# A change to a kernel

A Trainium2 kernel in raw Bass. Each change is traced through the code before it is run; then its result is given, and at the end why.

## The inputs

From the reference program:

~~~python
kernel_name = 'mk_seq_postln_d2_jaxref_r8_070d94'
~~~

The reference program's inputs, by name, type and shape:

~~~text
L0_attn_x: float32 [1, 2048, 128]
L0_attn_Wq: float32 [128, 1024]
L0_attn_Wk: float32 [128, 1024]
L0_attn_Wv: float32 [128, 1024]
L0_attn_Wo: float32 [1024, 128]
L0_attn_bo: float32 [128]
L0_ffn_W1: float32 [512, 128]
L0_ffn_b1: float32 [512]
L0_ffn_W2: float32 [128, 512]
L0_ffn_b2: float32 [128]
L1_attn_qkv_w: float32 [192, 128]
L1_attn_qkv_alpha: float32 [192, 1]
L1_attn_bias_q: float32 [1, 16, 1, 1]
L1_attn_bias_k: float32 [1, 16, 1, 1]
L1_attn_q_alpha: float32 [1, 16, 1, 1]
L1_attn_q_zp: float32 [1, 16, 1, 1]
L1_attn_k_alpha: float32 [1, 16, 1, 1]
L1_attn_k_zp: float32 [1, 16, 1, 1]
L1_attn_v_alpha: float32 [1, 16, 1, 1]
L1_attn_v_zp: float32 [1, 16, 1, 1]
L1_attn_attn_alpha: float32 [1, 16, 1, 1]
L1_attn_attn_zp: float32 [1, 16, 1, 1]
L1_attn_proj_w: float32 [128, 64]
L1_attn_proj_b: float32 [128]
L1_attn_proj_alpha: float32 [128, 1]
L1_ffn_Wg: float32 [128, 16]
L1_ffn_bg: float32 [16]
L1_ffn_W1: float32 [16, 128, 512]
L1_ffn_b1: float32 [16, 512]
L1_ffn_W2: float32 [16, 512, 128]
L1_ffn_b2: float32 [16, 128]
~~~

## The kernel

This version passes the check below. Parts that the changes do not touch are left out, as marked.

~~~python
from contextlib import ExitStack
import numpy as np
import concourse.bass as bass
from concourse import mybir
F32 = mybir.dt.float32
F16 = mybir.dt.float16
BF16 = mybir.dt.bfloat16
I32 = mybir.dt.int32
U32 = mybir.dt.uint32
ALU = mybir.AluOpType
ACT = mybir.ActivationFunctionType
AX = mybir.AxisListType.X
P = 128
S = 2048
D = 128
TILES = S // P
HEADS = 16
HD = 64
PAIRS = HEADS // 2
GROUPS = TILES // 4
RAW_MASK = -8e9
EXP_SCALE = 1.0 / 8.0
VW = 2 * HD + 1
VSTRIDE = VW + 1
ACC = 256
# ... lines 26 to 32 left out
        self.last = pair == 2 * group + 1
# ... lines 34 to 38 left out
NU = len(UNITS)
BODY = 2 * NU
# ... lines 41 to 75 left out
JOBS_PER_TRIP = 2 * sum(len(p) for p in PLAN)
# ... lines 77 to 80 left out
        self.before = index // 2 + (0 if trip is None else trip * (JOBS_PER_TRIP // 2))
        self.head = head
        self.side = head % 2
        self.kind = what[0]
# ... lines 85 to 101 left out
        steps, head, back = range(NU, BODY), 2, JOBS_PER_TRIP // 2
    else:
        steps, back = range(BODY), 0
# ... lines 105 to 110 left out
        def keep(name, shape, dt=F32):
            return kept.enter_context(nc.sbuf_tensor(name, shape, dt))
        def sb(name, shape, dt=F32):
            return ctx.enter_context(nc.sbuf_tensor(name, shape, dt))
        self.psum = kept.enter_context(nc.psum_tensor("psum", [P, 8, 512], F32))
        self.x = keep("x", [P, TILES, D])
        self.heads_out = keep("heads_out", [P, TILES, HEADS * HD])
        self.ident = keep("ident", [P, P])
# ... lines 119 to 150 left out
def setup(nc, m, ins, early, sem):
    wraw = [m.heads_out[:, t, :] for t in range(3)]
    loaded, consts, turned, ready = sem("loaded"), sem("consts"), sem("turned"), sem("ready")
    x_loaded = sem("x_loaded")
    cast, moved = sem("cast"), sem("moved")
    with nc.Block() as block:
# ... lines 157 to 167 left out
        def _(pool):
# ... lines 169 to 172 left out
            pool.affine_select(out=m.ident[:], in_=m.ident[:], compare_op=ALU.not_equal, fill=1.0,
                               base=0, pattern=[[-1, P]], channel_multiplier=1).then_inc(consts, 1)
            pool.affine_select(out=m.mask_ik[:], in_=m.mask_ik[:], compare_op=ALU.is_ge, fill=RAW_MASK,
                               base=0, pattern=[[-1, P]], channel_multiplier=1).then_inc(consts, 1)
            pool.affine_select(out=m.mask_ki[:], in_=m.mask_ki[:], compare_op=ALU.is_ge, fill=RAW_MASK,
                               base=0, pattern=[[1, P]], channel_multiplier=-1).then_inc(consts, 1)
# ... lines 179 to 221 left out
def attention(nc, m, sem):
# ... lines 223 to 229 left out
    exp_done = sem("exp_done")
# ... lines 231 to 241 left out
    with nc.Block() as block:
        @block.tensor
        def _(pe):
            def run(job):
                full, free = bank_full[job.bank], bank_free[job.bank]
# ... lines 247 to 288 left out
            def scores(trip, s):
# ... lines 290 to 294 left out
                if u.first:
                    job, back = shift_job(trip, head, u.group)
# ... lines 297 to 339 left out
        def _(act):
            def run(job):
                full, free = bank_full[job.bank], bank_free[job.bank]
                src = m.bank[job.bank]
# ... lines 344 to 369 left out
            def copy_acc(trip, s):
# ... lines 371 to 374 left out
                for b in range(2):
                    src = m.acc[b].rearrange("p (t n) -> p t n", n=ACC)[:, :, 0:VW]
# ... lines 377 to 393 left out
        def _(dve):
            def run(job):
                full, free = bank_full[job.bank], bank_free[job.bank]
                src = m.bank[job.bank]
# ... lines 398 to 472 left out
        def _(sp):
            def spread(heads, side):
                hi, lo = m.kq_hi, m.kq_lo
                for dst, src in ((m.k_hh[side][0:HD, :], hi[0:HD, :]), (m.q_hl[side][0:HD, :], hi[HD:P, :]),
                                 (m.k_hh[side][HD:P, :], hi[0:HD, :]), (m.q_hl[side][HD:P, :], lo[HD:P, :]),
                                 (m.k_l1[side][0:HD, :], lo[0:HD, :]), (m.q_hm[side][0:HD, :], hi[HD:P, :])):
                    sp.dma_start(dst, src).then_inc(kq_spread, 16)
            last = [j for j in jobs_of(None, None) if j.kind == "kq"][-2:]
            for j in last:
                sp.wait_ge(bank_free[j.bank], j.before + 1)
            spread(0, 0)
            with sp.Fori(0, PAIRS) as trip:
                for head in range(2):
                    for j in [j for j in jobs_of(trip, head * NU + LAST_KQ) if j.kind == "kq"]:
                        sp.wait_ge(bank_free[j.bank], j.before + 1)
                    spread(None, (head + 1) % 2)
ROUND = 12582912.0
EPS = 1e-5
FF = 512
FT = FF // P
Q1 = 64
H1 = 4
# ... lines 495 to 500 stand in the diff
          "L1_attn_q_zp", "L1_attn_k_zp", "L1_attn_v_zp", "L1_attn_attn_alpha", "L1_attn_attn_zp"]
BQ, BK, QA, KA, VA, QZ, KZ, VZ, AA, AZ = range(10)
class Chain:
    def __init__(self, engine, sem, base=0):
        self.engine, self.sem, self.base, self.count = engine, sem, base, 0
    def mark(self, instruction):
        instruction.then_inc(self.sem, 1)
        self.count += 1
    def wait(self):
        self.engine.wait_ge(self.sem, self.base + self.count)
    def step(self, instruction):
        self.mark(instruction)
        self.wait()
def moments(dve, c, stats, mv):
    c.mark(dve.tensor_tensor(mv[:, :, 0:2], stats[:, :, 1:3], stats[:, :, 4:6], ALU.add))
    c.step(dve.tensor_tensor(mv[:, :, 2:3], stats[:, :, 1:2], stats[:, :, 4:5], ALU.subtract))
    c.step(dve.scalar_tensor_tensor(mv[:, :, 3:4], mv[:, :, 2:3], 0.25, mv[:, :, 2:3], ALU.mult, ALU.mult))
    c.mark(dve.tensor_scalar(mv[:, :, 0:1], mv[:, :, 0:1], 0.5, None, ALU.mult))
    c.step(dve.scalar_tensor_tensor(mv[:, :, 1:2], mv[:, :, 1:2], 1.0 / D, mv[:, :, 3:4], ALU.mult, ALU.add))
class Tail:
    def __init__(self, nc, m, ctx):
        def sb(name, shape, dt=F32):
            return ctx.enter_context(nc.sbuf_tensor(name, shape, dt))
        self.nc = nc
        self.ew1 = sb("ew1", [P, SLOTS, FF])
        self.ew2 = sb("ew2", [P, SLOTS, FT, D])
        self.eb2 = sb("eb2", [P, EXPERTS, D])
        self.x2 = sb("x2", [P, TILES, D])
# ... lines 529 to 535 left out
        self.y1 = m.x
        self.free = m.heads_out[:].rearrange("p t n -> p (t n)")
# ... lines 538 to 540 left out
        self.pb_b = sb("pb_b", [P, D])
        self.bg_b = sb("bg_b", [P, EXPERTS])
# ... lines 543 to 545 left out
        self.sb = lambda name, shape, dt=F32: ctx.enter_context(self.nc.sbuf_tensor(name, shape, dt))
def load_expert(queue, t, ins, e):
    s = e % SLOTS
    queue.dma_start(t.ew1[:, s, :], ins["L1_ffn_W1"][e, :, :]).then_inc(t.w_loaded[s], 16)
    queue.dma_start(t.ew2[:, s, :, :], ins["L1_ffn_W2"][e, :, :].rearrange("(f p) n -> p f n", p=P))\
        .then_inc(t.w_loaded[s], 16)
def layer0_rest(nc, m, t, ins, early, sem):
    sb = t.sb
# ... lines 554 to 559 left out
    qkv = sb("qkv", [Q1, 3, D])
    qkv_a = sb("qkv_a", [Q1, 3, 1])
    qkv_ia = sb("qkv_ia", [Q1, 3, 1])
    qkv_q = sb("qkv_q", [Q1, 3, D], F16)
# ... lines 564 to 566 left out
    rounded = sb("rounded", [P, FF])
# ... lines 568 to 571 left out
    stats = sb("stats", [P, 4, 6])
    mv = sb("mv", [P, 4, 4])
    rstd = sb("rstd", [P, 4])
    dev = sb("dev", [P, 4])
# ... lines 576 to 589 left out
    loaded = sem("r_loaded")
    bo_loaded, b2_loaded, qkv_loaded = sem("bo_loaded"), sem("b2_loaded"), sem("qkv_loaded")
    xb_done = sem("xb_done")
    wo_hi_done, wo_lo_done = sem("wo_hi_done"), sem("wo_lo_done")
    sums_made, sums_added = sem("sums_made"), sem("sums_added")
# ... lines 595 to 601 stand in the diff
    ot_lo_first, ot_lo_done = sem("ot_lo_first"), sem("ot_lo_done")
    y_done, y_read = sem("y_done"), sem("y_read")
    def pair(name):
        return [sem(f"{name}0"), sem(f"{name}1")]
    dev_asked, dev_done = pair("dev_asked"), pair("dev_done")
# ... lines 607 to 611 left out
    up_lo_done, down_done = sem("up_lo_done"), sem("down_done")
    chain = sem("r_chain")
# ... lines 614 to 619 left out
    with nc.Block() as block:
        @block.sync
        def _(sp):
            with nc.allow_non_contiguous_dma("small parameters, once"):
                sp.dma_start(t.bo_b[:], ins["L0_attn_bo"].partition_broadcast(P)).then_inc(bo_loaded, 16)
                sp.dma_start(qkv[:], ins["L1_attn_qkv_w"].rearrange("(a p) n -> p a n", p=Q1)).then_inc(qkv_loaded, 16)
# ... lines 626 to 641 left out
        def _(pe):
# ... lines 643 to 687 left out
            def up_product(g, f):
                if f == 0:
                    pe.wait_ge(xt_done[0], g + 1)
                if f >= 2:
                    pe.wait_ge(up_done, g * FT + f - 1)
# ... lines 693 to 695 left out
            def down_product(g):
                pe.wait_ge(up_lo_done, (g + 1) * FT)
# ... lines 698 to 702 left out
                last.then_inc(down_done, 1)
# ... lines 704 to 712 left out
            pe.wait_ge(quantised, 1)
            for f in range(FT):
                pe.transpose(halves(up_bank[0])[:, f * P:(f + 1) * P], w1q[:, f * P:(f + 1) * P], m.ident16[:])
                last = pe.transpose(halves(up_bank[1])[:, f * P:(f + 1) * P], w2q[:, f * P:(f + 1) * P], m.ident16[:])
# ... lines 717 to 723 stand in the diff
            def step(g):
                ffn, norm, projection = g >= 0, g + 1 < GROUPS, g + 2 < GROUPS
                def half(j):
                    if projection:
                        if j < 8:
                            turn_o(g + 2, j)
                        if j > 1:
                            project(g + 2, j - 2)
                if ffn:
                    up_product(g, 0)
                    up_product(g, 1)
                half(0)
                if ffn:
                    up_product(g, 2)
                half(1)
                if ffn:
                    up_product(g, 3)
                half(2)
                half(3)
                if norm:
                    turn_x(g + 1, 0)
                half(4)
                if g > 0:
                    range_product(g - 1)
                if ffn:
                    if g == 0:
                        pe.wait_ge(w_placed, 2)
                    down_product(g)
                half(5)
                half(6)
                half(7)
                half(8)
                half(9)
                if ffn:
                    turn_x(g, 1)
                else:
                    turn_qkv()
# ... lines 761 to 764 left out
        def _(act):
# ... lines 766 to 779 left out
            def place_x(g, n):
                dst = x1t[g % 2][:] if n == 0 else t.x2t[:, :, g * G:(g + 1) * G]
# ... lines 782 to 793 left out
            def step(g):
                ffn, norm, projection = g >= 0, g + 1 < GROUPS, g + 2 < GROUPS
                def half(j):
                    if projection:
                        high_o(g + 2, j)
                if ffn:
                    relu(g, 0)
                    relu(g, 1)
                half(0)
                if norm:
                    deviation(g + 1, 0)
                if ffn:
                    relu(g, 2)
                half(1)
                if ffn:
                    relu(g, 3)
                if norm:
                    high_x(g + 1, 0)
                half(2)
                half(3)
                if norm:
                    place_x(g + 1, 0)
                half(4)
                half(5)
                if ffn:
                    deviation(g, 1)
                half(6)
                half(7)
                if ffn:
                    high_x(g, 1)
                    place_x(g, 1)
                else:
                    act.wait_ge(w_turned, 2)
                    act.activation(t.wkq1[:], halves(down_bank)[:, 0:3 * Q1], ACT.Copy).then_inc(w_placed, 1)
# ... lines 828 to 830 left out
        def _(dve):
# ... lines 832 to 836 left out
            dve.tensor_reduce(part[:, 1:2], m.ffn_w2[:], AX, ALU.add, apply_absolute_value=True).then_inc(sums_made, 1)
            dve.wait_ge(wo_hi_done, 1)
            dve.tensor_tensor(wo_lo[:], m.wo[:], wo_hi[:], ALU.subtract).then_inc(wo_lo_done, 1)
# ... lines 840 to 842 left out
            dve.reciprocal(inv_gamma[:], gamma[:])
            dve.reciprocal(qkv_ia[:], qkv_a[:]).then_inc(scale_made, 1)
            dve.wait_ge(bo_loaded, 16)
            for j in range(8):
                low_o(dve, 0, j).then_inc(ot_lo_first, 1)
                if j % 2:
# ... lines 849 to 854 stand in the diff
                c.wait()
                moments(dve, c, stats, mv)
                dve.tensor_scalar(rstd[:], mv[:, :, 1], EPS, None, ALU.add).then_inc(dev_asked[n], 1)
                dve.wait_ge(dev_done[n], g + 1)
                c.step(dve.reciprocal(rstd[:], dev[:]))
                for k in range(4):
                    last = dve.tensor_scalar(x[:, k, :], r[n][:, k, :], mv[:, k, 0:1], rstd[:, k:k + 1],
# ... lines 862 to 866 left out
                dve.tensor_tensor(x_lo[n][:], x, x_hi[n][:], ALU.subtract).then_inc(x_lo_done[n], 1)
            def extremes(g):
                dve.wait_ge(range_full, g + 1)
                c.mark(dve.tensor_reduce(t.ext[:, 0, g:g + 1], range_bank, AX, ALU.max))
                dve.tensor_reduce(t.ext[:, 1, g:g + 1], range_bank, AX, ALU.min).then_inc(range_read, 1)
            def step(g):
                if g + 1 < GROUPS:
                    n = g + 1
                    dve.wait_ge(y_done, n + 1)
                    dve.tensor_tensor(r[0][:], y_bank.rearrange("p (a n) -> p a n", n=D), m.x[:, n * 4:n * 4 + 4, :],
                                      ALU.add).then_inc(y_read, 1)
                    dve.wait_ge(y_read, n + 2)
                    norm(n, 0, x1[:])
                    dve.tensor_tensor(x1b[n % 2][:], x1[:], t.b2_b[:].unsqueeze(1).broadcast_to([P, 4, D]), ALU.add)\
                        .then_inc(x1b_done, 1)
                if g > 0:
                    extremes(g - 1)
                if g >= 0:
                    dve.wait_ge(down_done, g + 1)
                    dve.wait_ge(x1b_done, g + 1)
                    c.step(dve.tensor_tensor(r[1][:], down_bank.rearrange("p (a n) -> p a n", n=D), x1b[g % 2][:], ALU.add))
                    norm(g, 1, t.x2[:, g * 4:g * 4 + 4, :])
            dve.wait_ge(xb_done, GROUPS)
# ... lines 890 to 893 left out
            c.wait()
            dve.wait_ge(range_read, GROUPS)
# ... lines 896 to 898 left out
        def _(pool):
            pool.sem_inc(y_read, 1)
            pool.wait_ge(scale_made, 1)
            count = 0
            def step(i):
                nonlocal count
                i.then_inc(rounding, 1)
                count += 1
                pool.wait_ge(rounding, count)
            for k, (w, q) in enumerate(((m.ffn_w1[:].rearrange("p a n -> p (a n)"), w1q), (m.ffn_w2[:], w2q))):
                step(pool.tensor_scalar(rounded[:], w, inv_gamma[:, k:k + 1], ROUND, ALU.mult, ALU.add))
                step(pool.tensor_scalar(rounded[:], rounded[:], -ROUND, 1.0, ALU.add, ALU.min))
                last = pool.tensor_scalar(q[:], rounded[:], -1.0, None, ALU.max)
# ... lines 912 to 927 stand in the diff
            def step_of(g):
                ffn, projection = g >= 0, g + 2 < GROUPS
                def half(j):
                    if projection:
                        low_o(pool, g + 2, j).then_inc(ot_lo_done, 1)
                if ffn:
                    low_up(g, 0)
                    low_up(g, 1)
                half(0)
                if ffn:
                    low_up(g, 2)
                half(1)
                if ffn:
# ... lines 941 to 949 stand in the diff
def attention1_check(nc, m, t, sem):
    sb = t.sb
    v = sb("v_row", [1, 2, P])
# ... lines 953 to 960 stand in the diff
        def _(pe):
            for k in range(2):
                last = turn_rows(pe, m.psum[0:1, 4, k * P:(k + 1) * P], t.ext1[:, k:k + 1], m.ident[:])
            last.then_inc(full, 1)
        @block.vector
        def _(dve):
            c = Chain(dve, chain)
# ... lines 968 to 989 left out
            dve.tensor_scalar(small[:, 1, :], small[:, 0, :], -SCALE1, None, ALU.mult).then_inc(asked, 1)
# ... lines 991 to 993 left out
            c.step(dve.tensor_scalar(small[:, 4, :], t.row[:, AZ, :], ROUND, -ROUND, ALU.add, ALU.add))
            c.mark(dve.tensor_scalar(small[:, 5, :], small[:, 4, :], -128.0, None, ALU.is_ge))
            c.mark(dve.tensor_scalar(small[:, 6, :], small[:, 4, :], 127.0, None, ALU.is_le))
            c.wait()
            c.step(dve.tensor_tensor(small[:, 3, :], small[:, 3, :], small[:, 5, :], ALU.mult))
            c.step(dve.tensor_tensor(small[:, 3, :], small[:, 3, :], small[:, 6, :], ALU.mult))
            c.step(dve.tensor_reduce(small[:, 7, 0:1], small[:, 3, :], AX, ALU.min))
# ... lines 1001 to 1012 stand in the diff
            act.activation(small[:, 2, :], small[:, 1, :], ACT.Exp).then_inc(expd, 1)
def attention1_general(nc, m, t, sem):
    sb = t.sb
    qt = t.free[0:Q1, 0:3 * S].rearrange("p (a n) -> p a n", n=S)
# ... lines 1017 to 1035 left out
    pe_done, dve_done, act_done, pool_done = sem("g_pe"), sem("g_dve"), sem("g_act"), sem("g_pool")
# ... lines 1037 to 1041 left out
    with nc.Block() as block:
        @block.gpsimd
        def _(pool):
            taken = pool.value_load(t.bad[0:1, 0:1], min_val=0, max_val=1)
            with pool.If(taken):
                pool.memset(seln[:], 1.0).then_inc(pool_done, 1)
                pool.wait_ge(pool_done, 1)
                pool.affine_select(out=sel[:], in_=seln[:], compare_op=ALU.is_ge, fill=0.0, base=0,
                                   pattern=[[-H1, HEADS]], channel_multiplier=1).then_inc(pool_done, 1)
                pool.wait_ge(pool_done, 2)
                pool.affine_select(out=sel[:], in_=sel[:], compare_op=ALU.is_ge, fill=0.0, base=H1 - 1,
                                   pattern=[[H1, HEADS]], channel_multiplier=-1).then_inc(pool_done, 1)
# ... lines 1054 to 1113 left out
        def _(dve):
            taken = dve.value_load(t.bad[0:1, 0:1], min_val=0, max_val=1)
            with dve.If(taken):
# ... lines 1117 to 1159 left out
                with dve.Fori(0, HEADS) as h:
                    with dve.Fori(0, TILES) as i:
# ... lines 1162 to 1167 left out
                        dve.wait_ge(pe_done, p0 + 1)
                        c.step(dve.tensor_reduce(nmax[:], flat(0), AX, ALU.max, negate=True))
                        dve.wait_ge(act_done, h * TILES + i + 1)
# ... lines 1171 to 1175 left out
                        dve.wait_ge(pe_done, p0 + 2)
                        c.step(dve.tensor_copy(at[:], flat(4)))
                        dve.wait_ge(pe_done, p0 + 3)
# ... lines 1179 to 1181 left out
                with dve.Fori(0, TILES) as i:
                    p0 = HEADS * TILES * PE1 + PE0 + i * PE2
                    c = Chain(dve, dve_done, HEADS * TILES * DVE1 + DVE0 + i * DVE2)
                    c.step(dve.tensor_copy(oi[:], o1[:, bass.ds(i, 1), :].rearrange("p a n -> p (a n)")))
                    dve.wait_ge(pe_done, p0 + 1)
                    c.step(dve.tensor_copy(ot[:], m.psum[0:Q1, 0, 0:P]))
# ... lines 1188 to 1212 stand in the diff
    lm = sb("e_lm", [P, TILES, EXPERTS])
    ex = sb("e_ex", [P, TILES, EXPERTS])
    top = sb("e_top", [P, TILES, 8])
    topi = sb("e_topi", [P, TILES, 8], U32)
# ... lines 1217 to 1223 stand in the diff
    pos = sb("e_pos", [P, TILES])
    keep = sb("e_keep", [P, TILES])
# ... lines 1226 to 1306 stand in the diff
                    act.wait_ge(down_full, e - 1)
                for f in range(FT):
# ... lines 1309 to 1348 stand in the diff
                                     xet[:, e * P:(e + 1) * P], start=True, stop=True)
                last.then_inc(up_full, 1)
            def down(e):
                pe.wait_ge(up_done, e + 1)
                if e > 1:
                    pe.wait_ge(down_done, e - 1)
# ... lines 1355 to 1359 left out
            for e in range(1, EXPERTS):
                up(e)
                down(e - 1)
            down(EXPERTS - 1)
# ... lines 1364 to 1418 stand in the diff
          "L1_attn_q_zp", "L1_attn_k_alpha", "L1_attn_k_zp", "L1_attn_v_alpha", "L1_attn_v_zp",
          "L1_attn_attn_alpha", "L1_attn_attn_zp", "L1_attn_proj_w", "L1_attn_proj_b", "L1_attn_proj_alpha",
          "L1_ffn_Wg", "L1_ffn_bg", "L1_ffn_W1", "L1_ffn_b1", "L1_ffn_W2", "L1_ffn_b2"]
def build(nc, ins, out):
    with ExitStack() as kept:
        def sem(name):
            return kept.enter_context(nc.semaphore(name))
        with ExitStack() as ctx:
            m = Memory(nc, kept, ctx)
            early = sem("early")
            setup(nc, m, ins, early, sem)
            attention(nc, m, sem)
        t = Tail(nc, m, kept)
        t.w_loaded = [sem(f"w_loaded{i}") for i in range(SLOTS)]
        for phase in (lambda c: layer0_rest(nc, m, t, ins, early, sem), lambda c: attention1_check(nc, m, t, sem),
                      lambda c: attention1_general(nc, m, t, sem), lambda c: experts(nc, m, t, ins, out, sem)):
# ... lines 1435 to 1437 left out
def kernel(**inputs):
# ... lines 1439 to 1441 left out
    arrays, ins = {}, {}
    for name in INPUTS:
        a = np.ascontiguousarray(inputs[name])
        arrays[f"in_{name}"] = a
        ins[name] = nc.dram_tensor(f"in_{name}", a.shape, mybir.dt.from_np(a.dtype), kind="ExternalInput").ap()
# ... lines 1447 to 1450 left out
~~~

## The check

Each version is built for the chip and then run in the instruction-level simulator with its race detector on. The run must end, and the outputs must be finite and agree with the reference within bounds. A version can fail by a data race, a semaphore race, a deadlock, NaN or inf, wrong values, a read of memory that it has not written, or a refusal by the build. The simulator fills memory that was never written with NaN and refuses most reads of bytes that still belong to an earlier tile.

## Change 1, to the kernel above

~~~diff
--- before.py
+++ after.py
@@ -495,6 +495,8 @@
 SCALE1 = H1 ** -0.5
 EXPERTS = 16
 CAP = S // EXPERTS
+ROW = D + 2
+YE = 4
 SLOTS = 8
 G = 512
 PARAMS = ["L1_attn_bias_q", "L1_attn_bias_k", "L1_attn_q_alpha", "L1_attn_k_alpha", "L1_attn_v_alpha",
@@ -595,7 +597,7 @@
     prep = sem("r_prep")
     scale_made = sem("scale_made")
     rounding = sem("rounding")
-    quantised = sem("quantised")
+    quantised, qkv_quantised = sem("quantised"), sem("qkv_quantised")
     w_turned, w_placed = sem("w_turned"), sem("w_placed")
     o_turned = sem("o_turned")
     ot_hi_done = sem("ot_hi_done")
@@ -717,7 +719,7 @@
             last.then_inc(w_turned, 1)
             pe.wait_ge(w_placed, 1)
             def turn_qkv():
-                pe.wait_ge(quantised, 2)
+                pe.wait_ge(qkv_quantised, 1)
                 for k in range(3):
                     last = pe.transpose(halves(down_bank)[:, k * Q1:(k + 1) * Q1], qkv_q[:, k, :], m.ident16[0:Q1, 0:Q1])
                 last.then_inc(w_turned, 1)
@@ -849,6 +851,11 @@
                     x = m.x[:, j // 2 * 4:j // 2 * 4 + 4, :]
                     dve.tensor_tensor(x, x, t.bo_b[:].unsqueeze(1).broadcast_to([P, 4, D]), ALU.add).then_inc(xb_done, 1)
             c = Chain(dve, chain)
+            for k in range(3):
+                c.mark(dve.tensor_scalar(qkv[:, k, :], qkv[:, k, :], qkv_ia[:, k, :], -8.0, ALU.mult, ALU.max))
+            c.wait()
+            c.step(dve.tensor_scalar(qkv[:], qkv[:], 7.0, ROUND, ALU.min, ALU.add))
+            dve.tensor_scalar(qkv_q[:], qkv[:], -ROUND, None, ALU.add).then_inc(qkv_quantised, 1)
             def norm(g, n, x):
                 for k in range(4):
                     c.mark(dve.bn_stats(stats[:, k, :], r[n][:, k, :]))
@@ -912,16 +919,6 @@
                 if k == 0:
                     step(last)
             last.then_inc(quantised, 1)
-            pool.wait_ge(quantised, 1)
-            def quantise_qkv():
-                for k in range(3):
-                    w = rounded[0:Q1, k * D:(k + 1) * D]
-                    step(pool.tensor_scalar(w, qkv[:, k, :], qkv_ia[:, k, :], -8.0, ALU.mult, ALU.max))
-                    step(pool.tensor_scalar(w, w, 7.0, ROUND, ALU.min, ALU.add))
-                    last = pool.tensor_scalar(qkv_q[:, k, :], w, -ROUND, None, ALU.add)
-                    if k < 2:
-                        step(last)
-                last.then_inc(quantised, 1)
             def low_up(g, f):
                 pool.wait_ge(up_done, g * FT + f + 1)
                 pool.tensor_tensor(up_lo[:, f, :], up[:, f, :], up_hi[:, f, :], ALU.subtract).then_inc(up_lo_done, 1)
@@ -941,9 +938,7 @@
                     low_up(g, 3)
                 for j in range(2, 8):
                     half(j)
-            step_of(-1)
-            quantise_qkv()
-            for g in range(GROUPS):
+            for g in range(-1, GROUPS):
                 step_of(g)
 def turn_rows(pe, out, cols, ident):
     return pe.matmul(out, cols, ident, start=True, stop=True)
@@ -953,8 +948,10 @@
     mag = sb("mag", [1, 3, P])
     small = sb("small", [1, 8, HEADS])
     prm = sb("prm", [1, 8, HEADS])
-    zero_done, t.zeroed = sem("c_zero"), sem("c_zeroed")
-    t.rows_in = nc.dram_tensor("expert_rows", (S, D), F32, kind="Internal").ap()
+    empty = t.free[:, 0:TILES * ROW].rearrange("p (a n) -> p a n", n=ROW)
+    zero_done, filled = sem("c_zero"), sem("c_filled")
+    t.rows_in = nc.dram_tensor("expert_rows", (S, ROW), F32, kind="Internal").ap()
+    t.rows_out = nc.dram_tensor("expert_out", (S, D), F32, kind="Internal").ap()
     full, chain, asked, expd = (sem("c_full"), sem("c_chain"), sem("c_asked"), sem("c_exp"))
     with nc.Block() as block:
         @block.tensor
@@ -1001,12 +998,17 @@
             c.step(dve.tensor_scalar(t.bad[:], small[:, 7, 0:1], -1.0, 1.0, ALU.mult, ALU.add))
         @block.gpsimd
         def _(pool):
+            pool.memset(empty[:, :, 0:D], 0.0).then_inc(zero_done, 1)
+            pool.memset(empty[:, :, D:ROW].bitcast(I32), 2 * S).then_inc(zero_done, 1)
             pool.memset(t.y1[:], 0.0).then_inc(zero_done, 1)
+            pool.tensor_tensor(t.x2[:], t.x2[:], t.pb_b[:].unsqueeze(1).broadcast_to([P, TILES, D]),
+                               ALU.add).then_inc(zero_done, 1)
         @block.sync
         def _(sp):
-            sp.wait_ge(zero_done, 1)
-            sp.dma_start(t.rows_in.rearrange("(e c) d -> c e d", c=P), t.y1[:]).then_inc(t.zeroed, 16)
-            sp.wait_ge(t.zeroed, 16)
+            sp.wait_ge(zero_done, 2)
+            sp.dma_start(t.rows_in.rearrange("(e c) d -> c e d", c=P), empty[:]).then_inc(filled, 16)
+            sp.dma_start(t.rows_out.rearrange("(e c) d -> c e d", c=P), empty[:, :, 0:D]).then_inc(filled, 16)
+            sp.wait_ge(filled, 32)
         @block.scalar
         def _(act):
             act.wait_ge(asked, 1)
@@ -1188,25 +1190,15 @@
                     dve.wait_ge(pe_done, p0 + 2)
                     c.step(dve.tensor_copy(t.y1[:, bass.ds(i, 1), :].rearrange("p a n -> p (a n)"), m.psum[:, 1, 0:D]))
                     assert c.count == DVE2
-def norm_all(dve, c, r, x, stats, mv, var, dev, asked, devd, nth):
-    for k in range(TILES):
-        c.mark(dve.bn_stats(stats[:, k, :], r[:, k, :]))
-    c.wait()
-    moments(dve, c, stats, mv)
-    dve.tensor_scalar(var[:], mv[:, :, 1], EPS, None, ALU.add).then_inc(asked, 1)
-    dve.wait_ge(devd, nth)
-    c.step(dve.reciprocal(var[:], dev[:]))
-    for k in range(TILES):
-        c.mark(dve.tensor_scalar(x[:, k, :], r[:, k, :], mv[:, k, 0:1], var[:, k:k + 1], ALU.subtract, ALU.mult))
-    c.wait()
 def experts(nc, m, t, ins, out, sem):
     sb = t.sb
     r = sb("e_r", [P, TILES, D])
-    x3 = sb("e_x3", [P, TILES, D])
+    x3 = sb("e_x3", [P, TILES, ROW])
     stats = sb("e_stats", [P, TILES, 6])
     mv = sb("e_mv", [P, TILES, 4])
     var = sb("e_var", [P, TILES])
     dev = sb("e_dev", [P, TILES])
+    rstd = sb("e_rstd", [P, TILES])
     wg = sb("e_wg", [P, EXPERTS])
     x3t = t.free[:, 0:S]
     logit = sb("e_logit", [P, TILES, EXPERTS])
@@ -1217,7 +1209,7 @@
     idx = sb("e_idx", [P, TILES])
     iota = sb("e_iota", [P, EXPERTS])
     hot = sb("e_hot", [P, TILES, EXPERTS], BF16)
-    before = sb("e_before", [P, TILES, EXPERTS], BF16)
+    before = sb("e_before", [P, TILES + 1, EXPERTS], BF16)
     tri = sb("e_tri", [P, P], BF16)
     onesb = sb("e_onesb", [P, P], BF16)
     cnt = sb("e_cnt", [P, TILES, EXPERTS])
@@ -1226,81 +1218,95 @@
     gate = sb("e_gate", [P, TILES])
     slot = sb("e_slot", [P, TILES])
     slotu = sb("e_slotu", [P, TILES], U32)
-    xe = t.free[:, S:2 * S].rearrange("p (a n) -> p a n", n=D)
+    xe = sb("e_xe", [P, EXPERTS, ROW])
     xet = sb("e_xet", [P, EXPERTS * CAP])
-    w1 = [t.ew1[:, i, :] for i in range(SLOTS)]
-    w2 = [t.ew2[:, i, :, :] for i in range(SLOTS)]
     b1 = sb("e_b1", [P, EXPERTS, FT])
     b1r = sb("e_b1r", [EXPERTS, FF])
     h = [sb(f"e_h{i}", [P, FT, CAP]) for i in range(2)]
-    ye = [sb(f"e_ye{i}", [P, D]) for i in range(2)]
-    back = t.free[:, 2 * S:3 * S].rearrange("p (a n) -> p a n", n=D)
-    rows_in = t.rows_in
-    rows_out = nc.dram_tensor("expert_out", (S, D), F32, kind="Internal").ap()
-    chain, asked, devd, pe_done, act_done = sem("e_chain"), sem("e_asked"), sem("e_devd"), sem("e_pe"), sem("e_act")
-    loaded, consts, slots = sem("e_loaded"), sem("e_consts"), sem("e_slots")
-    scattered, gathered, turned = sem("e_scattered"), sem("e_gathered"), sem("e_turned")
-    xe_loaded = sem("e_xe")
+    ye = [sb(f"e_ye{i}", [P, D]) for i in range(YE)]
+    back = t.free[:, S:2 * S].rearrange("p (a n) -> p a n", n=D)
+    rows_in, rows_out = t.rows_in, t.rows_out
+    w1 = [t.ew1[:, i, :] for i in range(SLOTS)]
+    w2 = [t.ew2[:, i, :, :] for i in range(SLOTS)]
     w_loaded = t.w_loaded
+    loaded = sem("e_loaded")
+    consts = sem("e_consts")
+    chain = sem("e_chain")
+    asked, dev_done = sem("e_asked"), sem("e_dev_done")
+    x3_ready = sem("e_x3_ready")
+    x3_turned, x3_placed = sem("e_x3_turned"), sem("e_x3_placed")
+    logits_full = sem("e_logits_full")
+    lm_ready, exp_done = sem("e_lm_ready"), sem("e_exp_done")
+    hot_ready, counted = sem("e_hot_ready"), sem("e_counted")
+    slots_ready, scattered = sem("e_slots_ready"), sem("e_scattered")
+    b1_turned, b1_placed = sem("e_b1_turned"), sem("e_b1_placed")
+    xe_loaded = [sem(f"e_xe_loaded{b}") for b in range(4)]
+    xe_turned, xe_placed = sem("e_xe_turned"), sem("e_xe_placed")
     up_full, up_done, down_full, down_done = sem("e_upf"), sem("e_upd"), sem("e_dnf"), sem("e_dnd")
-    y_stored, back_zero, stored, copied = [sem("e_ys0"), sem("e_ys1")], sem("e_bz"), sem("e_stored"), sem("e_copied")
-    x3_ready, hot_ready, stored_ready = sem("e_x3r"), sem("e_hotr"), sem("e_storer")
-    def tile_rows(a):
-        return a.rearrange("(e c) d -> c e d", c=P)
+    y_sent = [sem(f"e_y_sent{i}") for i in range(YE)]
+    back_loaded = [sem(f"e_back_loaded{g}") for g in range(GROUPS)]
+    last_asked, last_dev = sem("e_last_asked"), sem("e_last_dev")
+    out_ready, stored = sem("e_out_ready"), sem("e_stored")
+    def tiles(g):
+        return slice(4 * g, 4 * g + 4)
     with nc.Block() as block:
         @block.sync
         def _(sp):
             sp.dma_start(wg[:], ins["L1_ffn_Wg"]).then_inc(loaded, 16)
             sp.dma_start(b1r[:], ins["L1_ffn_b1"]).then_inc(loaded, 16)
             sp.wait_ge(scattered, 16 * TILES)
-            sp.dma_start(xe[:], tile_rows(rows_in)).then_inc(xe_loaded, 16)
-            for e in range(EXPERTS):
+            for b in range(4):
+                src = rows_in[4 * b * P:(4 * b + 4) * P, :].rearrange("(e c) d -> c e d", c=P)
+                sp.dma_start(xe[:, tiles(b), :], src).then_inc(xe_loaded[b], 16)
+            for e in range(EXPERTS - SLOTS):
                 sp.wait_ge(down_done, e + 1)
-                sp.dma_start(rows_out[e * P:(e + 1) * P, :], ye[e % 2][:]).then_inc(y_stored[e % 2], 16)
-                if e + SLOTS < EXPERTS:
-                    load_expert(sp, t, ins, e + SLOTS)
-            sp.wait_ge(stored_ready, 1)
-            sp.dma_start(out.rearrange("a (t p) d -> p (a t) d", p=P), x3[:]).then_inc(stored, 16)
-            sp.wait_ge(stored, 16)
+                load_expert(sp, t, ins, e + SLOTS)
+            for i in range(YE):
+                sp.wait_ge(y_sent[i], 16 * (EXPERTS // YE))
+            for g in range(GROUPS):
+                src = rows_out[4 * g * P:(4 * g + 4) * P, :].rearrange("(t p) d -> p t d", p=P)
+                sp.dma_start(back[:, tiles(g), :], src).then_inc(back_loaded[g], 16)
+            for g in range(GROUPS):
+                sp.wait_ge(out_ready, g + 1)
+                dst = out[:, 4 * g * P:(4 * g + 4) * P, :].rearrange("a (t p) d -> p (a t) d", p=P)
+                sp.dma_start(dst, r[:, tiles(g), :]).then_inc(stored, 16)
+            sp.wait_ge(stored, 16 * GROUPS)
         @block.gpsimd
         def _(pool):
-            k = 0
-            def step(i):
-                nonlocal k
-                i.then_inc(consts, 1)
-                k += 1
-                pool.wait_ge(consts, k)
-            step(pool.iota(iota[:], [[1, EXPERTS]], base=0, channel_multiplier=0, allow_small_or_imprecise_dtypes=True))
-            step(pool.memset(onesb[:], 1.0))
-            step(pool.affine_select(out=tri[:], in_=onesb[:], compare_op=ALU.is_ge, fill=0.0, base=0,
-                                    pattern=[[1, P]], channel_multiplier=-1))
-            pool.memset(back[:], 0.0).then_inc(back_zero, 1)
-            pool.wait_ge(slots, 1)
-            for k2 in range(TILES):
-                pool.indirect_dma_start(rows_in, bass.IndirectOffsetOnAxis(slotu[:, k2:k2 + 1], 0), x3[:, k2, :], None,
+            pool.iota(x3[:, :, D:D + 1].bitcast(I32), [[P, TILES], [1, 1]], base=0, channel_multiplier=1)\
+                .then_inc(consts, 1)
+            pool.memset(onesb[:], 1.0).then_inc(consts, 1)
+            pool.iota(iota[:], [[1, EXPERTS]], base=0, channel_multiplier=0,
+                      allow_small_or_imprecise_dtypes=True).then_inc(consts, 1)
+            pool.wait_ge(consts, 3)
+            pool.affine_select(out=tri[:], in_=onesb[:], compare_op=ALU.is_ge, fill=0.0, base=0,
+                               pattern=[[1, P]], channel_multiplier=-1).then_inc(consts, 1)
+            pool.wait_ge(consts, 4)
+            for k in range(TILES):
+                pool.wait_ge(slots_ready, k // 4 + 1)
+                pool.indirect_dma_start(rows_in, bass.IndirectOffsetOnAxis(slotu[:, k:k + 1], 0), x3[:, k, :], None,
                                         bounds_check=S - 1, oob_is_err=False).then_inc(scattered, 16)
-            for s in range(2):
-                pool.wait_ge(y_stored[s], 16 * (EXPERTS // 2))
-            pool.wait_ge(back_zero, 1)
-            for k2 in range(TILES):
-                pool.indirect_dma_start(back[:, k2, :], None, rows_out, bass.IndirectOffsetOnAxis(slotu[:, k2:k2 + 1], 0),
-                                        bounds_check=S - 1, oob_is_err=False).then_inc(gathered, 16)
+            for e in range(EXPERTS):
+                pool.wait_ge(down_done, e + 1)
+                pool.indirect_dma_start(rows_out, bass.IndirectOffsetOnAxis(xe[:, e, D:D + 1].bitcast(U32), 0),
+                                        ye[e % YE][:], None, bounds_check=S - 1, oob_is_err=False)\
+                    .then_inc(y_sent[e % YE], 16)
         @block.scalar
         def _(act):
             act.wait_ge(asked, 1)
-            act.activation(dev[:], var[:], ACT.Sqrt).then_inc(devd, 1)
+            act.activation(dev[:], var[:], ACT.Sqrt).then_inc(dev_done, 1)
+            act.wait_ge(b1_turned, 1)
+            act.activation(b1[:].rearrange("p e f -> p f e"), m.psum[:, 6, 0:FT * EXPERTS].rearrange("p (f e) -> p f e", e=EXPERTS),
+                           ACT.Copy).then_inc(b1_placed, 1)
+            for g in range(GROUPS):
+                act.wait_ge(x3_turned, g + 1)
+                act.activation(x3t[:, g * G:(g + 1) * G], m.psum[:, g, :], ACT.Copy).then_inc(x3_placed, 1)
+            act.wait_ge(lm_ready, GROUPS)
+            act.activation(ex[:], lm[:], ACT.Exp).then_inc(exp_done, 1)
             for b in range(4):
-                act.wait_ge(pe_done, b + 1)
-                act.activation(x3t[:, b * G:(b + 1) * G], m.psum[:, b, :], ACT.Copy).then_inc(act_done, 1)
-            act.wait_ge(asked, 2)
-            act.activation(ex[:], lm[:], ACT.Exp).then_inc(devd, 1)
-            for b in range(4):
-                act.wait_ge(turned, b + 1)
-                act.activation(xet[:, b * G:(b + 1) * G], m.psum[:, b, :], ACT.Copy).then_inc(copied, 1)
-            act.wait_ge(turned, 5)
-            act.activation(b1[:].rearrange("p e f -> p f e"), m.psum[:, 4, 0:FT * EXPERTS].rearrange("p (f e) -> p f e", e=EXPERTS),
-                           ACT.Copy).then_inc(copied, 1)
-            act.wait_ge(copied, 5)
+                act.wait_ge(xe_turned, b + 1)
+                act.activation(xet[:, b * G:(b + 1) * G], m.psum[:, b, :], ACT.Copy).then_inc(xe_placed, 1)
+            act.wait_ge(b1_placed, 1)
             for e in range(EXPERTS):
                 act.wait_ge(up_full, e + 1)
                 if e > 1:
@@ -1309,40 +1315,54 @@
                     last = act.activation(h[e % 2][:, f, :], m.psum[:, 4 + e % 2, f * P:(f + 1) * P], ACT.Relu,
                                           bias=b1[:, e, f:f + 1])
                 last.then_inc(up_done, 1)
-            act.wait_ge(asked, 3)
-            act.activation(dev[:], var[:], ACT.Sqrt).then_inc(devd, 1)
+            for g in range(GROUPS):
+                act.wait_ge(last_asked, g + 1)
+                act.activation(dev[:, tiles(g)], var[:, tiles(g)], ACT.Sqrt).then_inc(last_dev, 1)
         @block.tensor
         def _(pe):
-            pe.wait_ge(x3_ready, 1)
+            pe.wait_ge(loaded, 32)
+            for f in range(FT):
+                last = pe.transpose(m.psum[:, 6, f * EXPERTS:(f + 1) * EXPERTS], b1r[:, f * P:(f + 1) * P],
+                                    m.ident[0:EXPERTS, 0:EXPERTS])
+            last.then_inc(b1_turned, 1)
+            def turn(g):
+                pe.wait_ge(x3_ready, g + 1)
+                for k in range(4):
+                    last = pe.transpose(m.psum[:, g, k * P:(k + 1) * P], x3[:, 4 * g + k, 0:D], m.ident[:])
+                last.then_inc(x3_turned, 1)
+            def logits(g):
+                pe.wait_ge(x3_placed, g + 1)
+                for k in range(4 * g, 4 * g + 4):
+                    last = pe.matmul(m.psum[:, 4, k * EXPERTS:(k + 1) * EXPERTS], x3t[:, k * P:(k + 1) * P], wg[:],
+                                     start=True, stop=True)
+                last.then_inc(logits_full, 1)
+            def count(g):
+                pe.wait_ge(hot_ready, g + 1)
+                c = slice(4 * g * EXPERTS, (4 * g + 4) * EXPERTS)
+                pe.matmul(m.psum[:, 5, c], tri[:], hot[:, tiles(g), :].rearrange("p a n -> p (a n)"), start=True, stop=False)
+                pe.matmul(m.psum[:, 5, c], onesb[:], before[:, tiles(g), :].rearrange("p a n -> p (a n)"),
+                          start=False, stop=True).then_inc(counted, 1)
+            pe.wait_ge(consts, 4)
+            turn(0)
+            turn(1)
+            logits(0)
+            for g in range(GROUPS):
+                if g + 2 < GROUPS:
+                    turn(g + 2)
+                if g + 1 < GROUPS:
+                    logits(g + 1)
+                count(g)
             for b in range(4):
+                pe.wait_ge(xe_loaded[b], 16)
                 for k in range(4):
-                    last = pe.transpose(m.psum[:, b, k * P:(k + 1) * P], x3[:, 4 * b + k, :], m.ident[:])
-                last.then_inc(pe_done, 1)
-            pe.wait_ge(loaded, 32)
-            for k in range(TILES):
-                pe.wait_ge(act_done, k // 4 + 1)
-                last = pe.matmul(m.psum[:, 4, k * EXPERTS:(k + 1) * EXPERTS], x3t[:, k * P:(k + 1) * P], wg[:],
-                                 start=True, stop=True)
-            last.then_inc(pe_done, 1)
-            pe.wait_ge(hot_ready, 1)
-            pe.wait_ge(consts, 3)
-            pe.matmul(m.psum[:, 5, 0:TILES * EXPERTS], tri[:], hot[:].rearrange("p a n -> p (a n)"), start=True, stop=False)
-            pe.matmul(m.psum[:, 5, 0:TILES * EXPERTS], onesb[:], before[:].rearrange("p a n -> p (a n)"),
-                      start=False, stop=True).then_inc(pe_done, 1)
-            pe.wait_ge(xe_loaded, 16)
-            for b in range(4):
-                for k in range(4):
-                    last = pe.transpose(m.psum[:, b, k * P:(k + 1) * P], xe[:, 4 * b + k, :], m.ident[:])
-                last.then_inc(turned, 1)
-            pe.wait_ge(slots, 1)
-            for f in range(FT):
-                last = pe.transpose(m.psum[:, 4, f * EXPERTS:(f + 1) * EXPERTS], b1r[:, f * P:(f + 1) * P],
-                                    m.ident[0:EXPERTS, 0:EXPERTS])
-            last.then_inc(turned, 1)
-            pe.wait_ge(copied, 5)
+                    last = pe.transpose(m.psum[:, b, k * P:(k + 1) * P], xe[:, 4 * b + k, 0:D], m.ident[:])
+                last.then_inc(xe_turned, 1)
+            pe.wait_ge(slots_ready, GROUPS)
             def up(e):
                 if e > 1:
                     pe.wait_ge(up_done, e - 1)
+                if e % 4 == 0:
+                    pe.wait_ge(xe_placed, e // 4 + 1)
                 pe.wait_ge(w_loaded[e % SLOTS], 32 * (e // SLOTS + 1))
                 for f in range(FT):
                     last = pe.matmul(m.psum[:, 4 + e % 2, f * P:(f + 1) * P], w1[e % SLOTS][:, f * P:(f + 1) * P],
@@ -1364,55 +1384,97 @@
         @block.vector
         def _(dve):
             c = Chain(dve, chain)
-            c.step(dve.tensor_tensor(r[:], t.x2[:], t.y1[:], ALU.add))
-            c.step(dve.tensor_tensor(r[:], r[:], t.pb_b[:].unsqueeze(1).broadcast_to([P, TILES, D]), ALU.add))
-            norm_all(dve, c, r, x3, stats, mv, var, dev, asked, devd, 1)
-            dve.tensor_copy(pos[:], var[:]).then_inc(x3_ready, 1)
-            dve.wait_ge(pe_done, 5)
-            c.step(dve.tensor_tensor(logit[:], m.psum[:, 4, 0:TILES * EXPERTS].rearrange("p (a n) -> p a n", n=EXPERTS),
-                                     t.bg_b[:].unsqueeze(1).broadcast_to([P, TILES, EXPERTS]), ALU.add))
-            for k in range(TILES):
-                c.mark(dve.max(top[:, k, :], logit[:, k, :]))
-            c.wait()
-            for k in range(TILES):
-                c.mark(dve.max_index(topi[:, k, :], top[:, k, :], logit[:, k, :]))
-            dve.tensor_tensor(lm[:], logit[:], top[:, :, 0:1].broadcast_to([P, TILES, EXPERTS]), ALU.subtract)\
-                .then_inc(asked, 1)
-            c.wait()
-            c.step(dve.tensor_copy(idx[:], topi[:, :, 0]))
-            dve.wait_ge(consts, 3)
-            c.step(dve.tensor_tensor(hot[:], iota[:].unsqueeze(1).broadcast_to([P, TILES, EXPERTS]),
-                                     idx[:].unsqueeze(2).broadcast_to([P, TILES, EXPERTS]), ALU.is_equal))
+            for g in range(GROUPS):
+                c.step(dve.tensor_tensor(r[:, tiles(g), :], t.x2[:, tiles(g), :], t.y1[:, tiles(g), :], ALU.add))
+                for k in range(4 * g, 4 * g + 4):
+                    c.mark(dve.bn_stats(stats[:, k, :], r[:, k, :]))
             c.step(dve.memset(before[:, 0, :], 0.0))
-            for k in range(1, TILES):
-                ins_ = dve.tensor_tensor(before[:, k, :], before[:, k - 1, :], hot[:, k - 1, :], ALU.add)
-                if k < TILES - 1:
-                    c.step(ins_)
-            ins_.then_inc(hot_ready, 1)
-            dve.wait_ge(devd, 2)
+            moments(dve, c, stats, mv)
+            dve.tensor_scalar(var[:], mv[:, :, 1], EPS, None, ALU.add).then_inc(asked, 1)
+            dve.wait_ge(dev_done, 1)
+            c.step(dve.reciprocal(rstd[:], dev[:]))
+            def normed(g):
+                for k in range(4 * g, 4 * g + 4):
+                    last = dve.tensor_scalar(x3[:, k, 0:D], r[:, k, :], mv[:, k, 0:1], rstd[:, k:k + 1],
+                                             ALU.subtract, ALU.mult)
+                last.then_inc(x3_ready, 1)
+            def choose(g):
+                s = tiles(g)
+                dve.wait_ge(logits_full, g + 1)
+                c.step(dve.tensor_tensor(logit[:, s, :], m.psum[:, 4, 4 * g * EXPERTS:(4 * g + 4) * EXPERTS]
+                                         .rearrange("p (a n) -> p a n", n=EXPERTS),
+                                         t.bg_b[:].unsqueeze(1).broadcast_to([P, 4, EXPERTS]), ALU.add))
+                for k in range(4 * g, 4 * g + 4):
+                    c.mark(dve.max(top[:, k, :], logit[:, k, :]))
+                c.wait()
+                for k in range(4 * g, 4 * g + 4):
+                    c.mark(dve.max_index(topi[:, k, :], top[:, k, :], logit[:, k, :]))
+                dve.tensor_tensor(lm[:, s, :], logit[:, s, :], top[:, s, 0:1].broadcast_to([P, 4, EXPERTS]),
+                                  ALU.subtract).then_inc(lm_ready, 1)
+                c.wait()
+                c.step(dve.tensor_copy(idx[:, s], topi[:, s, 0]))
+                c.step(dve.tensor_tensor(hot[:, s, :], iota[:].unsqueeze(1).broadcast_to([P, 4, EXPERTS]),
+                                         idx[:, s].unsqueeze(2).broadcast_to([P, 4, EXPERTS]), ALU.is_equal))
+                for k in range(4 * g + 1, 4 * g + 5):
+                    last = dve.tensor_tensor(before[:, k, :], before[:, k - 1, :], hot[:, k - 1, :], ALU.add)
+                    if k < 4 * g + 4:
+                        c.step(last)
+                last.then_inc(hot_ready, 1)
+                if g + 1 < GROUPS:
+                    dve.wait_ge(hot_ready, g + 1)
+            def place(g):
+                s = tiles(g)
+                dve.wait_ge(counted, g + 1)
+                c.step(dve.tensor_tensor(cnt[:, s, :], m.psum[:, 5, 4 * g * EXPERTS:(4 * g + 4) * EXPERTS]
+                                         .rearrange("p (a n) -> p a n", n=EXPERTS), hot[:, s, :], ALU.mult))
+                c.step(dve.tensor_reduce(pos[:, s], cnt[:, s, :], AX, ALU.add))
+                c.mark(dve.tensor_scalar(keep[:, s], pos[:, s], float(CAP), None, ALU.is_le))
+                c.step(dve.tensor_scalar(slot[:, s], idx[:, s], float(CAP), 2.0 * S - 1.0, ALU.mult, ALU.add))
+                c.step(dve.tensor_tensor(slot[:, s], slot[:, s], pos[:, s], ALU.add))
+                c.step(dve.scalar_tensor_tensor(slot[:, s], keep[:, s], -2.0 * S, slot[:, s], ALU.mult, ALU.add))
+                dve.tensor_copy(slotu[:, s], slot[:, s]).then_inc(slots_ready, 1)
+            dve.wait_ge(consts, 4)
+            normed(0)
+            normed(1)
+            choose(0)
+            for g in range(GROUPS):
+                if g + 2 < GROUPS:
+                    normed(g + 2)
+                if g + 1 < GROUPS:
+                    choose(g + 1)
+                place(g)
+            dve.wait_ge(exp_done, 1)
             c.step(dve.tensor_reduce(gate[:], ex[:], AX, ALU.add))
             c.step(dve.reciprocal(gate[:], gate[:]))
-            dve.wait_ge(pe_done, 6)
-            c.step(dve.tensor_tensor(cnt[:], m.psum[:, 5, 0:TILES * EXPERTS].rearrange("p (a n) -> p a n", n=EXPERTS),
-                                     hot[:], ALU.mult))
-            c.step(dve.tensor_reduce(pos[:], cnt[:], AX, ALU.add))
-            c.step(dve.tensor_scalar(keep[:], pos[:], float(CAP), None, ALU.is_le))
             c.step(dve.tensor_tensor(gate[:], gate[:], keep[:], ALU.mult))
-            c.step(dve.tensor_scalar(slot[:], idx[:], float(CAP), -1.0, ALU.mult, ALU.add))
-            c.step(dve.tensor_tensor(slot[:], slot[:], pos[:], ALU.add))
-            c.step(dve.tensor_scalar(keep[:], keep[:], -2.0 * S, 2.0 * S, ALU.mult, ALU.add))
-            c.step(dve.tensor_tensor(slot[:], slot[:], keep[:], ALU.add))
-            dve.tensor_copy(slotu[:], slot[:]).then_inc(slots, 1)
             for e in range(EXPERTS):
                 dve.wait_ge(down_full, e + 1)
-                if e > 1:
-                    dve.wait_ge(y_stored[e % 2], 16 * (e // 2))
-                dve.tensor_tensor(ye[e % 2][:], m.psum[:, 6 + e % 2, 0:D], t.eb2[:, e, :], ALU.add).then_inc(down_done, 1)
-            dve.wait_ge(gathered, 16 * TILES)
-            c.step(dve.tensor_tensor(back[:], back[:], gate[:].unsqueeze(2).broadcast_to([P, TILES, D]), ALU.mult))
-            c.step(dve.tensor_tensor(r[:], x3[:], back[:], ALU.add))
-            norm_all(dve, c, r, x3, stats, mv, var, dev, asked, devd, 3)
-            dve.tensor_copy(pos[:], var[:]).then_inc(stored_ready, 1)
+                if e >= YE:
+                    dve.wait_ge(y_sent[e % YE], 16 * (e // YE))
+                dve.tensor_tensor(ye[e % YE][:], m.psum[:, 6 + e % 2, 0:D], t.eb2[:, e, :], ALU.add).then_inc(down_done, 1)
+            def last_norm(g):
+                dve.wait_ge(back_loaded[g], 16)
+                for k in range(4 * g, 4 * g + 4):
+                    c.mark(dve.scalar_tensor_tensor(r[:, k, :], back[:, k, :], gate[:, k:k + 1], x3[:, k, 0:D],
+                                                    ALU.mult, ALU.add))
+                c.wait()
+                for k in range(4 * g, 4 * g + 4):
+                    c.mark(dve.bn_stats(stats[:, k, :], r[:, k, :]))
+                c.wait()
+                moments(dve, c, stats[:, tiles(g), :], mv[:, tiles(g), :])
+                dve.tensor_scalar(var[:, tiles(g)], mv[:, tiles(g), 1], EPS, None, ALU.add).then_inc(last_asked, 1)
+            def finish(g):
+                dve.wait_ge(last_dev, g + 1)
+                c.step(dve.reciprocal(rstd[:, tiles(g)], dev[:, tiles(g)]))
+                for k in range(4 * g, 4 * g + 4):
+                    last = dve.tensor_scalar(r[:, k, :], r[:, k, :], mv[:, k, 0:1], rstd[:, k:k + 1],
+                                             ALU.subtract, ALU.mult)
+                last.then_inc(out_ready, 1)
+            last_norm(0)
+            for g in range(GROUPS):
+                if g + 1 < GROUPS:
+                    last_norm(g + 1)
+                finish(g)
 INPUTS = ["L0_attn_x", "L0_attn_Wq", "L0_attn_Wk", "L0_attn_Wv", "L0_attn_Wo", "L0_attn_bo",
           "L0_ffn_W1", "L0_ffn_b1", "L0_ffn_W2", "L0_ffn_b2",
           "L1_attn_qkv_w", "L1_attn_qkv_alpha", "L1_attn_bias_q", "L1_attn_bias_k", "L1_attn_q_alpha",
~~~

### Trace

1. Hunks in order.
- Adds `ROW = D + 2` (130) and `YE = 4`.
- New semaphore `qkv_quantised`; `turn_qkv` waits on it at 1 instead of `quantised` at 2.
- VectorE quantises `qkv` in place into `qkv_q`; GpSimd's `quantise_qkv` and its `quantised` wait are removed.
- `attention1_check`: `empty` [P,16,130] in `t.free`, `rows_in` (S,130), `rows_out` (S,128), semaphore `filled`; GpSimd does three memsets and adds `pb_b` to `t.x2`.
- `norm_all` removed; `x3` becomes [P,16,130]; new `rstd`, `xe` [P,16,130], four `ye`; `before` gains a 17th row; `back` moves to `t.free[:, S:2S]`.
- SP: four `xe` loads, expert reloads, four `back` loads, four stores from `r`.
- GpSimd: token-id iota into `x3` column 128, scatters per group, scatter of `ye` by ids from `xe`.
- ScalarE, TensorE, VectorE: routing pipelined per group over banks 0-3, 4, 5; `b1` moves to bank 6; last norm per group.

2. Is `qkv` loaded and `qkv_ia` ready before the VectorE quantise? `dve.reciprocal(qkv_ia[:], qkv_a[:]).then_inc(scale_made, 1)` is on VectorE itself, and no printed VectorE line waits on `scale_made`; the removed GpSimd version was behind `pool.wait_ge(scale_made, 1)`. The definition of `low_o` and lines 832-836 and 840-842, which may hold the `qkv_loaded` wait and waits that order the reciprocal, are left out. This stays undecided. `quantised` now reaches 1 only, and PE's printed wait is at 1.

3. `attention1_check`. SP waits `zero_done >= 2`; the first two increments come from the two `empty` memsets, which together cover columns 0:130. Both DMAs add 16 to `filled`, and the wait is for the full 32. The `y1` memset and the `x2` add have no printed waiter inside the block; the old `y1` memset was waited on by SP. Whether the block end orders them before `experts` is left open here. Whether a reader of `t.x2` exists in this block lies in lines 968-989, left out.

4. Are all 130 columns of `x3` written before the scatter reads them? The scatter line is `pool.indirect_dma_start(rows_in, ..., x3[:, k, :], ...)`, all 130 columns. Writers under the name `x3`: `normed` writes `x3[:, k, 0:D]` (columns 0-127), and `pool.iota(x3[:, :, D:D + 1].bitcast(I32), ...)` writes column 128. Column 129 (`D+1`) has no writer anywhere; `x3` is a fresh `sb("e_x3", ...)` whose bytes were either never written or belong to an earlier phase's tensor. The first scatter, k = 0, therefore reads unwritten bytes on every schedule. Under the check this is a refused read, whether those bytes belong to an earlier tile or were never written; by the code the word would go only to `rows_in` column 129 and `xe` column 129, which no compute reads. The scatter is issued after `slots_ready >= 1`, at the end of `place(0)`.

5. Bank 4, logits. PE order: `turn(0)`, `turn(1)`, `logits(0)`, then g = 0: `turn(2)`, `logits(1)`, `count(0)`. VectorE order: `normed(0)`, `normed(1)`, `choose(0)`, `normed(2)`, `choose(1)`, `place(0)`. `turn(2)` waits `x3_ready >= 3`, raised by `normed(2)`, which follows `choose(0)`'s `c.step` on the read of columns 0:64. So `logits(1)` writes columns 64:128 after that read finished.

6. Next trip. PE g = 1: `turn(3)` waits `x3_ready >= 4`; VectorE reaches `normed(3)` after `choose(1)` and `place(0)`. Before that, `count(0)` waits `hot_ready >= 1`. `logits(2)` thus follows `choose(1)`'s read. PE g = 2: no `turn`; `logits(3)` waits only `x3_placed >= 4`, and the preceding `count(1)` waited only `hot_ready >= 2` from `choose(1)`. VectorE's `choose(2)` reads `m.psum[:, 4, 128:192]` after `logits_full >= 3`. Nothing orders `logits(3)`, writing columns 192:256 of bank 4 on all 128 partitions, after that read. The Trainium skill page "PSUM — Partial Sum Buffer" states that two engines on one bank and quadrant collide even at disjoint columns. This is an unordered bank conflict.

7. Bank 5, counts. `count(0)` writes columns 0:64; `place(0)` reads them after `counted >= 1`. `count(1)` follows `turn(3)`, which waited on `normed(3)`, after `place(0)`: ordered. `count(2)` waits `hot_ready >= 3` from `choose(2)`. VectorE then runs `place(1)`, reading columns 64:128 with only `counted >= 2`. `count(2)` writes columns 128:192 with no edge to that read: a second conflict. `count(3)` against `place(2)` is the same, since `choose(3)` precedes `place(2)`.

8. Time order of findings 4, 6 and 7. The scatter of k = 0 needs only `place(0)`. `logits(3)` needs `normed(3)`, `turn(3)` and the ScalarE copy, all after `place(0)`; `count(2)` needs `choose(2)`, later still. The read of column 129 is released first, though its DMA carries a latency that may let the bank conflicts surface close to it.

9. `before` in `choose`. For g = 0, k runs 1..4; rows 1-3 are stepped, row 4 increments `hot_ready`, and the self-wait orders it before `choose(1)` reads it. `count(g)` reads rows 4g..4g+3 while the next `choose` writes 4g+5 onward: disjoint. Row 16 exists in the new shape. The accumulation pair in `count` uses `start=True` then `start=False` on the same columns with no other group between, so sums are right.

10. Slots. Kept: `idx*128 + 2S - 1 + pos - 2S = idx*128 + pos - 1`, within 0..2047. Dropped: at least 4096 + 128, skipped by `bounds_check`. Empty rows carry id 4096 and are skipped on the return scatter; dropped tokens read the zeros of `rows_out`.

11. Expert loop. `ye[e % 4]`: e = 4 waits `y_sent[0] >= 16`; e = 15 waits `y_sent[3] >= 48`; each slot ends at 64, which SP waits for. One DMA per slot is in flight, because the next follows `down_done`. Bank 6: `down(0)` follows `up_done >= 1`, and ScalarE waited `b1_placed` before its Relus. Banks 0-3: the `xe` transposes follow `scattered` at 256, hence `place(3)`, `logits(3)` and `x3_placed >= 4`. Bank 4 and 5 reuse follows `slots_ready >= 4`. `lm` is read by Exp after `lm_ready >= 4`.

12. Last norm. `last_norm(g+1)` and `finish(g)` touch disjoint tile slices; `var` and `dev` slices are ordered by `last_asked` and `last_dev`; stores wait `out_ready` and end at 64.

13. Weighing. The read of `x3` column 129, which nothing writes, is certain on every schedule and is released earliest. The conflicts on banks 4 and 5 are unordered too but come later; the undecided waits of steps 2 and 3 could bring a race earlier. The forecast is a failure by a read of unwritten or stale memory at the first scatter, with a data race as the close second.

Verdict before the run: it reads memory that it has not written, or goes out of bounds (chance of passing: 6 in 100).

### Result

The version read memory that it had not written, or went out of bounds.

~~~text
RuntimeError: Attempt to read data for sbuf tensor e_x3 (id: 133) accessed memory that's potentially conflicting with
  - v1 (line 114, 
~~~

## Trying a fix

Step 4 found this fault. The message names `e_x3` (id: 133), conflicting with earlier tensor `v1` (line 114), and is then cut. Column 129 needs a GpSimd write covered by `consts`; extending the iota supplies it while keeping each scattered row whole.

~~~diff
--- before.py
+++ after.py
@@ -1274,5 +1274,5 @@
         @block.gpsimd
         def _(pool):
-            pool.iota(x3[:, :, D:D + 1].bitcast(I32), [[P, TILES], [1, 1]], base=0, channel_multiplier=1)\
+            pool.iota(x3[:, :, D:ROW].bitcast(I32), [[P, TILES], [1, 2]], base=0, channel_multiplier=1)\
                 .then_inc(consts, 1)
             pool.memset(onesb[:], 1.0).then_inc(consts, 1)
~~~

The iota now writes columns 128 and 129. Column 128 keeps `P * k + p`; column 129 gets that value plus one and is only carried. The wait of VectorE for four `consts` orders both before any slot is ready and so before any scatter. No count or size changes. The hidden risk is the disjoint-column bank overlap of steps 6 and 7, if the detector judges whole banks, or a later expert-phase fault. A pass is more likely than not. Chance of passing: 70 in 100.

The patched version failed with a data race.

~~~text
PsumBankConflict: PSUM bank conflict (core 0): DVE READ(psum) and the earlier PE WRITE(psum) both use PSUM bank 4, partitions 0-31, and nothing orders them: the earlier instruction is PE instruction #8930 and engine DVE is only synchronized with PE instructions through #8924. Two engines may not access one 2048-byte PSUM bank within the same 32-partition quadrant at the same time, reads included and whether or not their bytes overlap (here partitions 0-127 on PE and 0-127 on DVE): the bank is one single-ported RAM per partition and the hardware does not arbitrate. On trn2 the NEFF runs to completion and NRT reports TRAINIUM_NC_ERROR_TYPE_PSUM_COLLISION (NRT_EXEC_COMPLETED_WITH_ERR, code 1004), a colliding read can return corrupted data and a colliding Activation or DVE write is mostly dropped; measured for every pairing of a PE write, an Activation read or write and a DVE read or write in one block, clean across quadrants and across banks. Order the two with a semaphore wait, or put them on different banks. (neuron-cc's scheduler fences such pairs, in a pass concourse does not run; T
~~~

### A second try, on top of the first

The run shows the first fault gone and another, which it hid, now showing. The message, cut after "a pass concourse does not run; T", reports a DVE read and earlier PE write #8930 unordered on bank 4; DVE is synchronised only through #8924. The likely pair is `choose(2)` and `logits(3)`: the read waits for `logits_full` at 3, while TensorE passes `count(1)` and `x3_placed` at 4 without waiting for that read. Change 1 split one routing pass into per-group slices sharing a bank. Each later `logits` needs `lm_ready` from the preceding `choose`, whose bank read is stepped first. Bank 5 has the same slip: `count(2)` against `place(1)` and `count(3)` against `place(2)`. Waiting for the preceding group's `slots_ready` orders them. Banks 6 and 7 are needed by `b1` and experts, so waits are simpler than moving slices.

~~~diff
--- before.py
+++ after.py
@@ -1333,4 +1333,6 @@
             def logits(g):
                 pe.wait_ge(x3_placed, g + 1)
+                if g > 0:
+                    pe.wait_ge(lm_ready, g)
                 for k in range(4 * g, 4 * g + 4):
                     last = pe.matmul(m.psum[:, 4, k * EXPERTS:(k + 1) * EXPERTS], x3t[:, k * P:(k + 1) * P], wg[:],
@@ -1339,4 +1341,6 @@
             def count(g):
                 pe.wait_ge(hot_ready, g + 1)
+                if g > 0:
+                    pe.wait_ge(slots_ready, g)
                 c = slice(4 * g * EXPERTS, (4 * g + 4) * EXPERTS)
                 pe.matmul(m.psum[:, 5, c], tri[:], hot[:, tiles(g), :].rearrange("p a n -> p (a n)"), start=True, stop=False)
~~~

Every `logits(g)` now follows the bank 4 read of `choose(g - 1)`, and every `count(g)` the bank 5 read of `place(g - 1)`. The new waits close no cycle: `choose(g - 1)` needs at most earlier logits and counts, and `place(g - 1)` needs `count(g - 1)` and `logits(g)`, all issued before. Later `xe`, expert and `b1` bank uses already have waits. The remaining risk is a hidden fault in the return scatter, the last norm or left-out lines; a pass is likely. Chance of passing: 83 in 100.

The patched version passed the check.

The passing run shows both faults gone; the version was not run on a chip. The patch cures the conflicts on banks 4 and 5. "Each later `logits` needs `lm_ready`" is too wide: `turn(2)` and `turn(3)` already ordered `logits(1)` and `logits(2)`, and `turn(3)` ordered `count(1)`. What it gives up is overlap, such as `logits(3)` beside the top-value search of `choose(2)`. No run tested the bank 5 wait alone.

## Why change 1 failed

Two rules decide the case. The check refuses most reads of bytes that an earlier tensor still owns, and it refused this one. Before the change, `x3` was [P, TILES, D] and `norm_all` wrote every column that the scatter read. By the code, the stale word would only travel into `rows_in` and `xe`, where the readers take `0:D` and `D:D + 1`, so this read would leave a chip's output untouched.

The second rule is the chip's: by the Trainium skill page "PSUM — Partial Sum Buffer", a TensorE write and a VectorE read must not meet in one bank and quadrant, disjoint columns included. Before the change, one `pe_done` increment followed all the logits and another followed the counts, and TensorE wrote nothing more to either bank until a wait on `slots`, raised after both reads.

The trace in hindsight. The forecast was right. Step 4 decided the first failure by listing the writers of `x3`; the result shows a refused read. Step 6 had also found the conflict on bank 4, and step 13 rightly expected it to come later. The second run bears that out.

Step 7's conflicts on bank 5 follow from the code but were reported by no run. Step 2 and the `t.x2` reader of step 3 rested on left-out lines; no message reports a fault in steps 2 and 3 and the patched version passed, yet these two points stay undecided from the printed code.

To carry over. When a change widens a tile to carry an extra field and a DMA moves the whole row, list the writer of every column up to the new width before the first full-row read. When it splits a pass into slices that share a PSUM bank, check each slice's write against the other slices' reads: where two engines touch the same quadrant of that bank, order the two with a wait, in either order, or put the slices on different banks.
